# A change to a kernel

A Trainium2 kernel in Tile for eight cores. Each change is traced through the code before it is run; then its result is given, and at the end why.

## The inputs

From the reference program:

~~~python
kernel_name = 'mk_xattn_ffn_d2_seqx_r2_41bdc3'
~~~

The reference program's inputs, by name, type and shape, before any split over the cores:

~~~text
x: bfloat16 [8, 512, 512]
ctx_1024: bfloat16 [8, 512, 512]
L0_xattn_Wq: bfloat16 [512, 512]
L0_xattn_bq: bfloat16 [512]
L0_xattn_Wk: bfloat16 [512, 512]
L0_xattn_bk: bfloat16 [512]
L0_xattn_Wv: bfloat16 [512, 512]
L0_xattn_bv: bfloat16 [512]
L0_xattn_Wo: bfloat16 [512, 512]
L0_xattn_bo: bfloat16 [512]
L0_ffn_Wc: bfloat16 [512, 32, 4]
L0_ffn_bc: bfloat16 [32, 4]
L0_ffn_W1: bfloat16 [32, 4, 512, 32]
L0_ffn_b1: bfloat16 [32, 4, 32]
L0_ffn_W2: bfloat16 [32, 4, 512, 32]
L0_ffn_b2: bfloat16 [32, 4, 512]
L1_xattn_igate_kernel: bfloat16 [1536, 8]
L1_xattn_igate_bias: bfloat16 [8]
L1_xattn_fgate_kernel: bfloat16 [1536, 8]
L1_xattn_fgate_bias: bfloat16 [8]
L1_ffn_W1: bfloat16 [2048, 512]
L1_ffn_b1: bfloat16 [2048]
L1_ffn_W2: bfloat16 [512, 2048]
L1_ffn_b2: bfloat16 [512]
~~~

## The kernel

This version passes the check below.

~~~python
import numpy as np
import concourse.bass as bass
import concourse.tile as tile
from concourse import mybir
from concourse.masks import make_identity
DT = mybir.dt
BF, F32, F16 = DT.bfloat16, DT.float32, DT.float16
A = mybir.ActivationFunctionType
O = mybir.AluOpType
E = mybir.EngineType
X = mybir.AxisListType.X
ALL = ("core_a", "core_b", "hbm")
GROUPS = [list(range(8))]
MAGIC = 12582912.0
HALF = 1536.0
LIMIT = 64.0
TC = 256
NC = 2
def input_shard_spec():
    return {
        "x": (ALL, None, None),
        "ctx_1024": (ALL, None, None),
        "L0_ffn_W1": (ALL, None, None, None),
        "L0_ffn_W2": (ALL, None, None, None),
        "L1_ffn_W1": (ALL, None),
        "L1_ffn_W2": (None, ALL),
    }
def kernel(tc, ins, outs):
    nc = tc.nc
    V, S, P, T_, SY = nc.vector, nc.scalar, nc.gpsimd, nc.tensor, nc.sync
    mmul = T_.matmul
    out = outs[0]
    S.preload_act_table_set("natural_log_exp_and_others")
    from contextlib import ExitStack
    es = ExitStack()
    with es:
        cst = es.enter_context(tc.sbuf_pool(name="cst", bufs=1))
        mm = es.enter_context(tc.tile_pool(name="mm", bufs=8, space=bass.MemoryType.PSUM))
        wk = es.enter_context(tc.sbuf_pool(name="wk", bufs=2))
        one = cst
        def mmt(shape, name, dt=F32):
            return mm.tile(shape, dt, name=name, tag="mm")
        ctx_raw = one.tile([128, 4, 512], BF, name="ctx_raw", tag="q0")
        xr = one.tile([128, 4, 512], BF, name="xr")
        wq = one.tile([128, 4, 512], BF, name="wq", tag="q1")
        wk_ = one.tile([128, 4, 512], BF, name="wk_", tag="q2")
        wv = one.tile([128, 4, 512], BF, name="wv", tag="q3")
        wo = one.tile([128, 4, 512], BF, name="wo")
        def wload(eng, t, w):
            eng.dma_start(out=t[:], in_=w.rearrange("(k p) e -> p k e", p=128))
        w1s = one.tile([128, 2, 512], BF, name="w1s")
        w2s = one.tile([128, 4, 256], BF, name="w2s")
        rows = one.tile([25, 128], BF, name="rows")
        wload(S, ctx_raw, ins["ctx_1024"][0])
        SY.dma_start(out=rows[0:4, :], in_=ins["L0_xattn_bq"][:].rearrange("(k p) -> k p", p=128))
        SY.dma_start(out=rows[4:8, :], in_=ins["L0_xattn_bk"][:].rearrange("(k p) -> k p", p=128))
        SY.dma_start(out=rows[8:24, :], in_=ins["L1_ffn_b1"][:].rearrange("(k p) -> k p", p=128))
        SY.dma_start(out=rows[24:25, :], in_=ins["L0_ffn_bc"][:].rearrange("e s -> (e s)").unsqueeze(0))
        wload(S, wk_, ins["L0_xattn_Wk"][:, :])
        wload(SY, xr, ins["x"][0])
        wload(S, wq, ins["L0_xattn_Wq"][:, :])
        wload(SY, wv, ins["L0_xattn_Wv"][:, :])
        ident = one.tile([128, 128], BF, name="ident")
        make_identity(nc, ident[:])
        def const(name, arr, dt=BF):
            t = one.tile(list(arr.shape), dt, name="c_" + name)
            d = nc.inline_tensor(np.ascontiguousarray(arr, dtype=np.float32), name="k_" + name)
            P.dma_start(out=t[:], in_=d[tuple(slice(None) for _ in arr.shape)])
            return t
        pi = np.arange(128)
        def bcast_row(name, v):
            t = one.tile([128, 512], BF, name=name)
            SY.dma_start(out=t[:], in_=v[:].unsqueeze(0).to_broadcast([128, 512]))
            return t
        bv_b = bcast_row("bv_b", ins["L0_xattn_bv"])
        SY.dma_start(out=w1s[:], in_=ins["L1_ffn_W1"][:].rearrange("(i p) d -> p i d", p=128))
        SY.dma_start(out=w2s[:], in_=ins["L1_ffn_W2"][:].rearrange("(j p) h -> p j h", p=128))
        w1m = one.tile([128, 16, 128], BF, name="w1m", tag="r0")
        w2m = one.tile([128, 16, 128], BF, name="w2m", tag="r1")
        SY.dma_start(out=w2m[:], in_=ins["L0_ffn_W2"][:].rearrange("e s (p j) f -> p (e s) (j f)", j=4))
        SY.dma_start(out=w1m[:], in_=ins["L0_ffn_W1"][:].rearrange("e s (p j) f -> p (e s) (j f)", j=4))
        bo_b = bcast_row("bo_b", ins["L0_xattn_bo"])
        wload(SY, wo, ins["L0_xattn_Wo"][:, :])
        wc = one.tile([128, 4, 128], BF, name="wc")
        SY.dma_start(out=wc[:], in_=ins["L0_ffn_Wc"][:].rearrange("(k p) e s -> p k (e s)", p=128))
        b1m = one.tile([32, 128], BF, name="b1m")
        SY.dma_start(out=b1m[:], in_=ins["L0_ffn_b1"][:].rearrange("e s f -> e (s f)"))
        b2m = one.tile([128, 512], BF, name="b2m")
        SY.dma_start(out=b2m[:], in_=ins["L0_ffn_b2"][:].rearrange("e s d -> (e s) d"))
        gk = one.tile([128, 12, 40], BF, name="gk")
        P.memset(gk[:], 0.0)
        SY.dma_start(out=gk[:, :, 0:8], in_=ins["L1_xattn_igate_kernel"][:].rearrange("(k p) h -> p k h", p=128))
        SY.dma_start(out=gk[:, :, 32:40], in_=ins["L1_xattn_fgate_kernel"][:].rearrange("(k p) h -> p k h", p=128))
        gbi = one.tile([8, 2], BF, name="gbi")
        SY.dma_start(out=gbi[:, 0:1], in_=ins["L1_xattn_igate_bias"][:].unsqueeze(1))
        SY.dma_start(out=gbi[:, 1:2], in_=ins["L1_xattn_fgate_bias"][:].unsqueeze(1))
        b2f_b = bcast_row("b2f_b", ins["L1_ffn_b2"])
        ob32 = const("ob32", (pi[:, None] // 32 == (np.arange(32)[None, :] // 8)))
        identf = const("identf", np.eye(128), F32)
        tie = const("tie", np.broadcast_to(np.linspace(0.0, 1e-6, 32, dtype=np.float32), (128, 32)).copy(), F32)
        blk = np.arange(32)
        selb1 = const("selb1", np.repeat((np.arange(32)[:, None] == blk[None, :]), 32, axis=1).astype(np.float32))
        bmask = const("bmask", (pi[:, None] // 32 == (np.arange(32)[None, :] // 8)))
        ut = np.zeros((128, 1032), np.float32)
        ut[pi, 8 * pi + 8] = 1.0
        utab = const("utab", ut)
        cmask = const("cmask", np.where(pi[:, None] > pi[None, :], -30000.0, 0.0))
        d8 = const("d8", (pi[:, None] % 32 == np.arange(8)[None, :]), F32)
        onesf = one.tile([128, 128], F32, name="onesf")
        V.memset(onesf[:], 1.0)
        ones8 = one.tile([8, 256], F32, name="ones8")
        V.memset(ones8[:], 1.0)
        nln8 = one.tile([128, 1], F32, name="nln8")
        V.memset(nln8[:], -float(np.log(8.0)))
        onesb = one.tile([128, 128], BF, name="onesb")
        V.memset(onesb[:], 1.0)
        onesh = one.tile([128, 1], F16, name="onesh")
        V.memset(onesh[:], 1.0)
        nhalf = one.tile([1, 128], F16, name="nhalf")
        V.memset(nhalf[:], -HALF)
        half = one.tile([128, 1], F32, name="half")
        V.memset(half[:], HALF)
        eps5 = one.tile([128, 1], F32, name="eps5")
        V.memset(eps5[:], 1e-5)
        def cp(e, o, i):
            if e == "v":
                V.tensor_copy(o, i)
            else:
                S.copy(o, i)
        def transp4(dst, src, e):
            ps = mmt([128, 4, 128], "tp", BF)
            for k in range(4):
                T_.transpose(ps[:, k, :], src[:, 128 * k:128 * k + 128], ident[:])
            cp(e, dst, ps[:])
        def layernorm(c, srcs, dst):
            n = len(srcs)
            mv = wk.tile([128, n, 2], F32, name="mv", tag="mv%d" % c, bufs=1)
            for t, s in enumerate(srcs):
                st = wk.tile([128, 6], F32, name="st", tag="st")
                V.bn_stats(st[:], s)
                V.bn_aggr(mv[:, t, :], st[:])
            lv = wk.tile([128, n], F32, name="lv", tag="lv%d" % c, bufs=1)
            rs = wk.tile([128, n], F32, name="rs", tag="rs%d" % c, bufs=1)
            S.activation(lv[:], mv[:, :, 1], A.Ln, bias=eps5[:])
            S.activation(rs[:], lv[:], A.Exp, scale=-0.5)
            for t, s in enumerate(srcs):
                V.tensor_scalar(dst[:, t, :], s, mv[:, t, 0:1], rs[:, t:t + 1], op0=O.subtract, op1=O.mult)
        order = {E.PE, E.DVE, E.Activation}
        ctxT = one.tile([128, 4, 512], BF, name="ctxT")
        cols = one.tile([128, 25], F32, name="cols")
        KT = one.tile([128, 4, 512], BF, name="KT", tag="dc0")
        ksq = one.tile([128, 4, 512], BF, name="ksq", tag="r2")
        kmx = None
        Vaug = one.tile([128, 4, 16, 33], BF, name="Vaug", tag="dc1")
        P.memset(Vaug[:, :, :, 32:33], 1.0)
        def vproj(t):
            ps = mmt([128, 16, 32], "vps")
            for k in range(4):
                mmul(ps[:], lhsT=ctxT[:, k, 128 * t:128 * t + 128], rhs=wv[:, k, :], start=k == 0, stop=k == 3)
            return ps
        def vbias(t, ps):
            V.tensor_tensor(Vaug[:, t, :, 0:32], ps[:], bv_b[:].rearrange("p (h d) -> p h d", d=32), O.add)
        def kproj():
            nonlocal kmx
            for t in range(4):
                transp4(ctxT[:, :, 128 * t:128 * t + 128], ctx_raw[:, t, :], "s")
            colsP = mmt([128, 25], "colsP", BF)
            T_.transpose(colsP[:], rows[:], ident[0:25, 0:25])
            V.tensor_copy(cols[:], colsP[:])
            yield
            for m in range(4):
                ps = mmt([128, 512], "kps")
                for k in range(4):
                    mmul(ps[:], lhsT=wk_[:, k, 128 * m:128 * m + 128], rhs=ctxT[:, k, :], start=k == 0, stop=k == 3)
                S.activation(ksq[:, m, :], ps[:], A.Square, bias=cols[:, 4 + m:5 + m])
                V.tensor_scalar(KT[:, m, :], ps[:], cols[:, 4 + m:5 + m], None, op0=O.add)
                if m % 2:
                    yield
            kmx = normmax(ksq, 512, "kmx")
        scale = 1.0 / float(np.sqrt(32.0))
        def normmax(sq, n, name):
            ps = mmt([128, n], name + "p")
            for hg in range(4):
                mmul(ps[32 * hg:32 * hg + 32, :], lhsT=ob32[:], rhs=sq[:, hg, :], start=True, stop=True, tile_position=(0, 32 * hg))
            m = one.tile([128, 1], F32, name=name)
            V.tensor_reduce(m[:], ps[:], axis=X, op=O.max)
            return m
        QTs, QSs, flags = {}, {}, {}
        def qproj(c):
            xn = wk.tile([128, 2, 512], BF, name="xn", tag="xn%d" % c, bufs=1)
            layernorm(c, [xr[:, 2 * c + t, :] for t in range(2)], xn)
            yield
            xnT = wk.tile([128, 4, TC], BF, name="xnT", tag="xnT%d" % c, bufs=1)
            for t in range(2):
                transp4(xnT[:, :, 128 * t:128 * t + 128], xn[:, t, :], "v")
            yield
            QT = wk.tile([128, 4, TC], BF, name="QT", tag="QT%d" % c, bufs=1)
            qsq = wk.tile([128, 4, TC], BF, name="qsq", tag="xn%d" % c, bufs=1)
            for m in range(4):
                ps = mmt([128, TC], "qps")
                for k in range(4):
                    mmul(ps[:], lhsT=wq[:, k, 128 * m:128 * m + 128], rhs=xnT[:, k, :], start=k == 0, stop=k == 3)
                S.activation(qsq[:, m, :], ps[:], A.Square, bias=cols[:, m:m + 1])
                V.tensor_scalar(QT[:, m, :], ps[:], cols[:, m:m + 1], None, op0=O.add)
            yield
            qmx = normmax(qsq, TC, "qmx%d" % c)
            vp = [vproj(0), vproj(1)] if c == 0 else []
            ind = one.tile([128, 1], BF, name="ind%d" % c)
            V.tensor_scalar(ind[:], qmx[:], kmx[:], (LIMIT / scale) ** 2, op0=O.mult, op1=O.is_gt)
            cnt = mmt([128, 1], "cnt")
            mmul(cnt[:], lhsT=onesb[:], rhs=ind[:], start=True, stop=True)
            sf = one.tile([128, 1], F32, name="sf%d" % c)
            V.tensor_scalar(sf[:], cnt[:], 0.5, None, op0=O.is_lt)
            fl = one.tile([1, 1], DT.int32, name="fl%d" % c)
            V.tensor_scalar(fl[:], cnt[0:1, :], 0.5, None, op0=O.is_gt)
            QS = wk.tile([128, 4, TC], BF, name="QS", tag="xnT%d" % c, bufs=1)
            V.tensor_scalar(QS[:], QT[:], sf[:], None, op0=O.mult)
            QTs[c], QSs[c], flags[c] = QT, QS, fl
            for t, ps in enumerate(vp):
                vbias(t, ps)
        def run(*gens):
            live = [[g, n] for g, n in gens]
            while live:
                for e in list(live):
                    for _ in range(e[1]):
                        if next(e[0], "end") == "end":
                            live.remove(e)
                            break
        xs = one.tile([128, 4, 512], F32, name="xs")
        for t in range(4):
            P.tensor_tensor(xs[:, t, :], xr[:, t, :], bo_b[:], O.add)
        ctxA = one.tile([128, 4, 8, 65], BF, name="ctxA")
        P.memset(ctxA[:, :, :, 64:65], 1.0)
        P.tensor_copy(ctxA[:, :, :, 0:64], ctx_raw[:].rearrange("p t (h d) -> p t h d", d=64))
        Ocs = {}
        def attn(c):
            QS = QSs[c]
            Oc = Ocs[c] = wk.tile([128, 2, 512], BF, name="Oc", tag="Oc%d" % c, bufs=1)
            def values(hg, PT):
                op = mmt([128, 2, 4, 33], "op")
                for t in range(2):
                    for r in range(4):
                        for kt in range(4):
                            mmul(op[:, t, r, :], lhsT=PT[:, r, kt, 128 * t:128 * t + 128],
                                 rhs=Vaug[:, kt, 4 * hg + r, :], start=kt == 0, stop=kt == 3)
                rc = wk.tile([128, 2, 4], F32, name="rc", tag="rc")
                V.reciprocal(rc[:], op[:, :, :, 32])
                V.tensor_tensor(Oc[:, :, 128 * hg:128 * hg + 128].rearrange("p t (r d) -> p t r d", d=32),
                                op[:, :, :, 0:32], rc[:].unsqueeze(3).to_broadcast([128, 2, 4, 32]), O.mult)
            def scores(n):
                hg, kp = n // 2, n % 2
                tl = [mmt([128, 2, TC], "s%d" % r) for r in range(4)]
                for k2 in range(2):
                    kt = 2 * kp + k2
                    for r in range(4):
                        mmul(tl[r][:, k2, :],
                             lhsT=KT[32 * r:32 * r + 32, hg, 128 * kt:128 * kt + 128],
                             rhs=QS[32 * r:32 * r + 32, hg, :], start=True, stop=True)
                return tl
            PTs = {}
            tl = scores(0)
            for n in range(8):
                hg, kp = n // 2, n % 2
                if kp == 0:
                    PTs[hg] = wk.tile([128, 4, 4, TC], BF, name="PT", tag="PT")
                for r in range(4):
                    S.activation(PTs[hg][:, r, 2 * kp:2 * kp + 2, :], tl[r][:], A.Exp, scale=scale)
                if n < 7:
                    tl = scores(n + 1)
                if c == 0 and n < 2:
                    vbias(2 + n, vproj(2 + n))
                if c == 0 and kp == 1:
                    if 0 < hg < 3:
                        load_flag(hg - 1)
                if kp == 0 and hg > 0:
                    values(hg - 1, PTs[hg - 1])
                yield
            values(3, PTs[3])
            yield
        regs = {}
        def load_flag(c):
            regs[c] = nc.values_load(flags[c][0:1, 0:1], min_val=0, max_val=1)
        def exact(c):
            QT, Oc = QTs[c], Ocs[c]
            with tc.If(regs[c] > 0):
                with tc.For_i(0, 4, 1) as hg:
                    for t in range(2):
                        for r in range(4):
                            kh = wk.tile([32, 512], BF, name="kh", tag="q2", bufs=3)
                            V.tensor_copy(kh[:], KT[32 * r:32 * r + 32, bass.ds(hg, 1), :].rearrange("p a b -> p (a b)"))
                            qh = wk.tile([32, 128], BF, name="qh", tag="f1k", bufs=3)
                            V.tensor_copy(qh[:], QT[32 * r:32 * r + 32, bass.ds(hg, 1), 128 * t:128 * t + 128].rearrange("p a b -> p (a b)"))
                            ps = mmt([128, 512], "xs")
                            mmul(ps[:], lhsT=qh[:], rhs=kh[:], start=True, stop=True)
                            nm = wk.tile([128, 2], F32, name="nm", tag="nm")
                            V.tensor_reduce(nm[:, 0:1], ps[:], axis=X, op=O.max)
                            V.tensor_scalar(nm[:, 0:1], nm[:, 0:1], -scale, None, op0=O.mult)
                            pe = wk.tile([128, 512], BF, name="pe", tag="q2", bufs=3)
                            S.activation(pe[:], ps[:], A.Exp, scale=scale, bias=nm[:, 0:1], accum_out=nm[:, 1:2])
                            pet = wk.tile([128, 4, 128], BF, name="pet", tag="q2", bufs=3)
                            transp4(pet[:], pe[:], "v")
                            po = mmt([128, 32], "po")
                            for kt in range(4):
                                mmul(po[:], lhsT=pet[:, kt, :],
                                     rhs=Vaug[:, kt, bass.ds(4 * hg + r, 1), 0:32].rearrange("p a b -> p (a b)"), start=kt == 0, stop=kt == 3)
                            V.reciprocal(nm[:, 1:2], nm[:, 1:2])
                            V.tensor_scalar(Oc[:, t, bass.ds(128 * hg + 32 * r, 32)], po[:], nm[:, 1:2], None, op0=O.mult)
        def oproj(c):
            Oc = Ocs[c]
            OT = wk.tile([128, 4, TC], BF, name="OT", tag="xnT%d" % c, bufs=1)
            for t in range(2):
                transp4(OT[:, :, 128 * t:128 * t + 128], Oc[:, t, :], "v")
            yield
            for t in range(2):
                ps = mmt([128, 512], "ops")
                for k in range(4):
                    mmul(ps[:], lhsT=OT[:, k, 128 * t:128 * t + 128], rhs=wo[:, k, :], start=k == 0, stop=k == 3)
                V.tensor_tensor(xs[:, 2 * c + t, :], ps[:], xs[:, 2 * c + t, :], O.add)
                yield
        def gather(every, mine):
            with tc.collective(replica_groups=GROUPS, shared_outs=[every], sems=1) as cc:
                (recv,) = cc.sems
                cc.remote_dma_broadcast_einops(every, mine, remote_sem=recv, repeat="R p f -> S p R f")
                cc.wait_inc(recv, 16, acquire=[every])
        W = {}
        def prep():
            part = one.tile([128, 2], F32, name="part")
            part_all = one.tile([128, 8, 2], F32, name="part_all")
            V.tensor_reduce(part[:, 0:1], w1s[:].rearrange("p a b -> p (a b)"), axis=X, op=O.add, apply_absolute_value=True)
            V.tensor_reduce(part[:, 1:2], w2s[:].rearrange("p a b -> p (a b)"), axis=X, op=O.add, apply_absolute_value=True)
            gather(part_all[:], part[:])
            yield
            w1a = one.tile([128, 8, 2048], BF, name="w1a", tag="w1a")
            w1o = one.tile([128, 4, 16, 32], BF, name="w1o", tag="r2")
            w2o = one.tile([128, 4, 16, 32], BF, name="w2o", tag="r3")
            P.tensor_copy(w1o[:], w1m[:].rearrange("p e (j f) -> p j e f", j=4))
            P.tensor_copy(w2o[:], w2m[:].rearrange("p e (j f) -> p j e f", j=4))
            gather(w1a[:], w1o[:].rearrange("p j e f -> p (j e f)"))
            yield
            yield
            w2t = one.tile([128, 4, 512], BF, name="w2t", tag="r0")
            for b in range(4):
                ps = mmt([128, 4, 128], "w2p", BF)
                for j in range(4):
                    T_.transpose(ps[:, j, :], w2o[:, j, 4 * b:4 * b + 4, :].rearrange("p e f -> p (e f)"), ident[:])
                V.tensor_copy(w2t[:, b, :].rearrange("p (q j) -> p j q", j=4), ps[:])
            w2a = one.tile([128, 8, 2048], BF, name="w2a", tag="w2a")
            gather(w2a[:], w2t[:].rearrange("p a b -> p (a b)"))
            yield
            psum2 = one.tile([128, 2], F32, name="psum2")
            V.tensor_reduce(psum2[:], part_all[:].rearrange("p r c -> p c r"), axis=X, op=O.add)
            wsp = mmt([128, 2], "wsp")
            mmul(wsp[:], lhsT=onesf[:], rhs=psum2[:], start=True, stop=True)
            ws = one.tile([128, 2], F32, name="ws")
            V.tensor_scalar(ws[:], wsp[:], 1.0 / (2048 * 512), 1e-5, op0=O.mult, op1=O.max)
            nws = one.tile([128, 2], F32, name="nws")
            V.tensor_scalar(nws[:], ws[:], -1.0, None, op0=O.mult)
            iws = one.tile([128, 2], F32, name="iws")
            V.reciprocal(iws[:], ws[:])
            ws127 = one.tile([128, 2], F32, name="ws127")
            V.tensor_scalar(ws127[:], ws[:], 1.0 / 127.0, None, op0=O.mult)
            yield
            def ternary(src, i, name):
                tm = one.tile([128, 1024], F32, name="tern", tag="r1")
                tq = src
                V.tensor_scalar(tq, src, ws[:, i:i + 1], nws[:, i:i + 1], op0=O.min, op1=O.max)
                V.tensor_scalar(tm[:], tq, iws[:, i:i + 1], MAGIC, op0=O.mult, op1=O.add)
                V.tensor_scalar(tq, tm[:], MAGIC, None, op0=O.subtract)
                return tq
            t1 = ternary(w1s[:].rearrange("p a b -> p (a b)"), 0, "t1q")
            yield
            t2 = ternary(w2s[:].rearrange("p a b -> p (a b)"), 1, "t2q")
            yield
            f1t = one.tile([128, 4, 256], BF, name="f1t", tag="r2")
            for i in range(2):
                ps = mmt([128, 4, 128], "f1p", BF)
                for k in range(4):
                    T_.transpose(ps[:, k, :], t1[:, 512 * i + 128 * k:512 * i + 128 * k + 128], ident[:])
                V.tensor_copy(f1t[:, :, 128 * i:128 * i + 128], ps[:])
            yield
            f2t = one.tile([128, 2, 512], F16, name="f2t", tag="r3")
            for i in range(2):
                ps = mmt([128, 4, 128], "f2p", BF)
                for j in range(4):
                    T_.transpose(ps[:, j, :], t2[:, 256 * j + 128 * i:256 * j + 128 * i + 128], ident[:])
                V.tensor_copy(f2t[:, i, :], ps[:].rearrange("p j q -> p (j q)"))
            W.update(w1a=w1a, w2a=w2a, f1t=f1t, f2t=f2t, ws=ws)
        def moe(c):
            xn = wk.tile([128, 2, 512], BF, name="xn2", tag="xn%d" % c, bufs=1)
            layernorm(c, [xs[:, 2 * c + t, :] for t in range(2)], xn)
            yield
            xnT = wk.tile([128, 4, TC], BF, name="xnT2", tag="xnT%d" % c, bufs=1)
            for t in range(2):
                transp4(xnT[:, :, 128 * t:128 * t + 128], xn[:, t, :], "v")
            yield
            lp = mmt([128, 8, 32], "lp")
            for k in range(4):
                mmul(lp[:], lhsT=wc[:, k, :], rhs=xnT[:, k, :], start=k == 0, stop=k == 3)
            L = wk.tile([128, 8, 32], F32, name="L", tag="f1k", bufs=3)
            V.scalar_tensor_tensor(L[:], lp[:], cols[:, 24:25], tie[:].unsqueeze(1).to_broadcast([128, 8, 32]), op0=O.add, op1=O.add)
            mx = wk.tile([128, 8], F32, name="mx", tag="mx%d" % c, bufs=1)
            V.tensor_reduce(mx[:], L[:], axis=X, op=O.max)
            pT = wk.tile([128, TC], BF, name="pT", tag="pT%d" % c, bufs=1)
            V.tensor_tensor(pT[:].rearrange("p (n t) -> p n t", t=32), L[:], mx[:].unsqueeze(2).to_broadcast([128, 8, 32]), O.is_equal)
            yield
            pp = mmt([128, 2, 128], "pp", BF)
            for t in range(2):
                T_.transpose(pp[:, t, :], pT[:, 128 * t:128 * t + 128], ident[:])
            perm = wk.tile([128, 2, 128], BF, name="perm", tag="perm%d" % c, bufs=1)
            V.tensor_copy(perm[:], pp[:])
            yield
            if c:
                yield from after(("moe", 0))
            gT = [one.tile([128, 2, 128, 8], BF, name="gT0", tag="q0"), one.tile([128, 2, 128, 8], BF, name="gT1", tag="q1")]
            for jp in range(2):
                tl = [mmt([128, 512], "g%d" % r) for r in range(4)]
                for j2 in range(2):
                    for t in range(2):
                        for r in range(4):
                            mmul(tl[r][:, (2 * j2 + t) * 128:(2 * j2 + t) * 128 + 128],
                                 lhsT=xn[32 * r:32 * r + 32, t, bass.ds(2 * jp + j2, 128, step=4)],
                                 rhs=perm[32 * r:32 * r + 32, t, :], start=True, stop=True)
                for r in range(4):
                    cp("s" if r == 0 or (c == 1 and r == 2) else "v",
                       gT[jp][:, :, :, bass.ds(r, 2, step=4)].rearrange("p j e t -> p j t e"),
                       tl[r][:].rearrange("p (j t e) -> p j t e", j=2, t=2))
                yield
            w1a, w2a = W["w1a"], W["w2a"]
            inner = wk.tile([128, 32, 32], BF, name="inner", tag="inner", bufs=1)
            for hb in range(2):
                ps = mmt([128, 16, 32], "inp")
                mmul(ps[:], lhsT=b1m[:], rhs=selb1[:, 512 * hb:512 * hb + 512], start=True, stop=False)
                for b16 in range(16):
                    b = 16 * hb + b16
                    w1v = w1a[:, b // 4, :].rearrange("p (j b f) -> p j b f", j=4, b=4)
                    for j in range(4):
                        mmul(ps[:, b16, :], lhsT=w1v[:, j, b % 4, :],
                             rhs=gT[j // 2][:, j % 2, 4 * b:4 * b + 4, :], start=False, stop=j == 3 and b16 == 15)
                V.scalar_tensor_tensor(inner[:, 16 * hb:16 * hb + 16, :], ps[:], 0.0,
                                       bmask[:].unsqueeze(1).to_broadcast([128, 16, 32]), op0=O.max, op1=O.mult)
                yield
            if c:
                ffn_weights()
            PB = one.tile([128, 8, TC], BF, name="PB", tag="q2")
            for g2 in range(4):
                ps = mmt([128, 2, TC], "pbp")
                for g in range(2):
                    for n in range(8):
                        o = 128 * (2 * g2 + g) - n + 8
                        mmul(ps[:, g, 32 * n:32 * n + 32], lhsT=utab[:, o:o + 128],
                             rhs=pT[:, 32 * n:32 * n + 32], start=True, stop=True)
                S.copy(PB[:, 2 * g2:2 * g2 + 2, :], ps[:])
                if g2 % 2:
                    yield
            Ra = [one.tile([128, 4, 512], BF, name="Ra%d" % z, tag="q%d" % z) for z in range(2)]
            for g in range(8):
                ps = mmt([128, 512], "rp")
                for q in range(4):
                    b = 4 * g + q
                    mmul(ps[32 * q:32 * q + 32, :], lhsT=inner[:, b, :],
                         rhs=w2a[:, b // 4, 512 * (b % 4):512 * (b % 4) + 512], start=True, stop=True,
                         tile_position=(0, 32 * q))
                cp("v" if g % 2 else "s", Ra[g // 4][:, g % 4, :], ps[:])
                if g % 2:
                    yield
            for t in range(2):
                yp = mmt([128, 512], "yp")
                mmul(yp[:], lhsT=pT[:, 128 * t:128 * t + 128], rhs=b2m[:], start=True, stop=False)
                for g in range(8):
                    mmul(yp[:], lhsT=PB[:, g, 128 * t:128 * t + 128], rhs=Ra[g // 4][:, g % 4, :], start=False, stop=g == 7)
                V.tensor_tensor(xs[:, 2 * c + t, :], yp[:], xs[:, 2 * c + t, :], O.add)
                yield
        GL = one.tile([128, 512], BF, name="GL")
        P.memset(GL[:], 0.0)
        P.memset(GL[64:72, :], 1.0)
        P.memset(GL[96:104, :], 1.0)
        GB = one.tile([128, TC], BF, name="GB")
        P.memset(GB[:], 0.0)
        P.memset(GB[0:8, :], 1.0)
        P.memset(GB[32:40, :], 1.0)
        gb = one.tile([8, 2], F32, name="gb")
        Fc = one.tile([8, 512], F32, name="Fc")
        Mc = one.tile([8, 512], F32, name="Mc")
        def mlstm(c):
            sl = slice(TC * c, TC * c + TC)
            qn = wk.tile([128, 2, 512], BF, name="qn", tag="xn%d" % c, bufs=1)
            layernorm(c, [xs[:, 2 * c + t, :] for t in range(2)], qn)
            yield
            qT = wk.tile([128, 4, TC], BF, name="qT", tag="xnT%d" % c, bufs=1)
            for t in range(2):
                transp4(qT[:, :, 128 * t:128 * t + 128], qn[:, t, :], "v")
            yield
            gp = mmt([40, TC], "gp")
            for n, k in enumerate((4, 5, 6, 7, 8, 9, 10, 11, 0, 1, 2, 3)):
                mmul(gp[:], lhsT=gk[:, k, :], rhs=qT[:, k, :] if k < 4 else ctxT[:, k % 4, sl], start=n == 0, stop=n == 11)
            if c == 0:
                V.tensor_copy(gb[:], gbi[:])
            def s8(name):
                return wk.tile([8, TC], F32, name=name, tag=name, bufs=1)
            fg, ig, ab, ex = (s8("g_" + q) for q in ("fg", "ig", "ab", "ex"))
            ln, lf, av = ab, ex, fg
            V.tensor_scalar(fg[:], gp[32:40, :], gb[:, 1:2], None, op0=O.add)
            V.tensor_scalar(ig[:], gp[0:8, :], gb[:, 0:1], None, op0=O.add)
            S.activation(ab[:], fg[:], A.Abs)
            S.activation(ex[:], ab[:], A.Exp, scale=-1.0)
            S.activation(ln[:], ex[:], A.Ln, bias=1.0)
            V.scalar_tensor_tensor(lf[:], fg[:], 0.0, ln[:], op0=O.min, op1=O.subtract)
            V.tensor_tensor_scan(Fc[:, sl], ones8[:], lf[:], 0.0 if c == 0 else Fc[:, TC * c - 1:TC * c], op0=O.mult, op1=O.add)
            V.tensor_tensor(av[:], ig[:], Fc[:, sl], O.subtract)
            V.tensor_tensor_scan(Mc[:, sl], av[:], av[:], -1e30 if c == 0 else Mc[:, TC * c - 1:TC * c], op0=O.max, op1=O.max)
            mt = ig
            V.tensor_tensor(mt[:], Fc[:, sl], Mc[:, sl], O.add)
            V.tensor_copy(GL[0:8, sl], av[:])
            V.tensor_tensor(GL[32:40, sl], av[:], GL[0:8, sl], O.subtract)
            nh = wk.tile([8, TC], BF, name="nh", tag="nh", bufs=1)
            V.tensor_scalar(nh[:], Mc[:, sl], -1.0, None, op0=O.mult)
            V.tensor_copy(GB[64:72, :], nh[:])
            V.scalar_tensor_tensor(GB[96:104, :], Mc[:, sl], -1.0, nh[:], op0=O.mult, op1=O.subtract)
            yield
            GR = one.tile([128, 8, TC], BF, name="GR", tag="q3")
            for h in range(8):
                (P if h >= 4 else V).tensor_scalar(GR[:, h, :], GB[:], d8[:, h:h + 1], None, op0=O.mult)
            yield
            mp = mmt([128, 2, 8], "mp")
            for t in range(2):
                T_.transpose(mp[:, t, :], mt[:, 128 * t:128 * t + 128], identf[0:8, 0:8])
            em = wk.tile([128, 2, 8], F32, name="em", tag="em%d" % c, bufs=1)
            V.tensor_scalar(em[:], mp[:], -1.0, 20.0, op0=O.mult, op1=O.min)
            S.activation(em[:], em[:], A.Exp)
            def blocks():
                off = 0
                for J in range(2 * c + 2):
                    i0 = 128 if J == 2 * c + 1 else 0
                    yield J, i0, TC - i0, off
                    off += TC
            yield
            for h2 in range(0, 8, 2):
                Cs = []
                for h in (h2, h2 + 1):
                    pr = slice(64 * (h % 2), 64 * (h % 2) + 64)
                    nb = 1 + c
                    ld = [mmt([128, 512], "ld") for _ in range(nb)]
                    qk = [mmt([128, 512], "qk") for _ in range(nb)]
                    for J, i0, w, off in blocks():
                        b_, o0 = off // 512, off % 512
                        mmul(ld[b_][:, o0:o0 + w], lhsT=GL[:, 128 * J:128 * J + 128], rhs=GR[:, h, i0:i0 + w], start=True, stop=J < 2 * c)
                        if J >= 2 * c:
                            mmul(ld[b_][:, o0:o0 + 128], lhsT=ident[:], rhs=cmask[:], start=False, stop=True)
                        mmul(qk[b_][:, o0:o0 + w], lhsT=ctxT[pr, h // 2, 128 * J:128 * J + 128], rhs=qT[pr, h // 2, i0:i0 + w], start=True, stop=True)
                    DC = one.tile([128, 2, 2, 512], BF, name="DC", tag="dc%d" % (h % 2))
                    D, C = DC[:, 0], DC[:, 1]
                    Cs.append(C)
                    for b_ in range(nb):
                        w = 384 if b_ == nb - 1 else 512
                        S.activation(D[:, b_, 0:w], ld[b_][:, 0:w], A.Exp, bias=nln8[:])
                        V.tensor_tensor(C[:, b_, 0:w], qk[b_][:, 0:w], D[:, b_, 0:w], O.mult)
                    yield
                u = mmt([128, 2, 2, 65], "u")
                for t in range(2):
                    js = [b for b in blocks() if b[0] <= 2 * c + t]
                    for a in range(2):
                        C = Cs[a]
                        for n, (J, i0, w, off) in enumerate(js):
                            bank, o0 = off // 512, off % 512
                            o0 += 128 * t - i0
                            mmul(u[:, t, a, :], lhsT=C[:, bank, o0:o0 + 128], rhs=ctxA[:, J, h2 + a, :], start=n == 0, stop=n == len(js) - 1)
                sq = wk.tile([128, 2, 2, 64], F32, name="sq", tag="f1k", bufs=3)
                S.activation(sq[:], u[:, :, :, 0:64], A.Square)
                ss = wk.tile([128, 2, 2], F32, name="ss", tag="ss")
                V.tensor_reduce(ss[:], sq[:], axis=X, op=O.add)
                n1 = wk.tile([128, 2, 2], F32, name="n1", tag="n1")
                S.activation(n1[:], u[:, :, :, 64], A.Abs)
                V.tensor_tensor(n1[:], n1[:], em[:, :, h2:h2 + 2], O.max)
                V.tensor_scalar(n1[:], n1[:], 1e-6, 1e-3, op0=O.add, op1=O.mult)
                V.tensor_tensor(n1[:], n1[:], n1[:], O.mult)
                V.scalar_tensor_tensor(ss[:], ss[:], 1.0 / 64.0, n1[:], op0=O.mult, op1=O.add)
                S.activation(ss[:], ss[:], A.Ln)
                S.activation(ss[:], ss[:], A.Exp, scale=-0.5)
                hx = wk.tile([128, 2, 2, 64], F32, name="hx", tag="f1k", bufs=3)
                V.tensor_tensor(hx[:], u[:, :, :, 0:64], ss[:].unsqueeze(3).to_broadcast([128, 2, 2, 64]), O.mult)
                xv = xs[:, 2 * c:2 * c + 2, 64 * h2:64 * h2 + 128]
                P.tensor_tensor(xv, xv, hx[:].rearrange("p t h d -> p t (h d)"), O.add)
                yield
        def ffn(c):
            ws = W["ws"]
            sc = wk.tile([128, 2, 4], F32, name="sc", tag="sc%d" % c, bufs=1)
            xq = wk.tile([128, 2, 512], BF, name="xq", tag="xn%d" % c, bufs=1)
            lnf = one.tile([128, 2, 512], F32, name="lnf", tag="q2")
            layernorm(c, [xs[:, 2 * c + t, :] for t in range(2)], lnf)
            for t in range(2):
                xv = lnf[:, t, :]
                V.tensor_reduce(sc[:, t, 0:1], xv, axis=X, op=O.max, apply_absolute_value=True)
                V.tensor_scalar(sc[:, t, 0:1], sc[:, t, 0:1], 1e-5, 1.0 / 127.0, op0=O.max, op1=O.mult)
                V.reciprocal(sc[:, t, 1:2], sc[:, t, 0:1])
                V.tensor_tensor(sc[:, t, 2:3], sc[:, t, 0:1], ws[:, 0:1], O.mult)
                tm = wk.tile([128, 512], F32, name="tq", tag="tq")
                V.tensor_scalar(tm[:], xv, sc[:, t, 1:2], MAGIC, op0=O.mult, op1=O.add)
                V.tensor_scalar(xq[:, t, :], tm[:], MAGIC, sc[:, t, 2:3], op0=O.subtract, op1=O.mult)
                xv = xs[:, 2 * c + t, :]
                P.tensor_tensor(xv, xv, b2f_b[:], O.add)
            f1a, f2a = W["f1a"], W["f2a"]
            yield
            xqT = wk.tile([128, 4, TC], BF, name="xqT", tag="xnT%d" % c, bufs=1)
            for t in range(2):
                transp4(xqT[:, :, 128 * t:128 * t + 128], xq[:, t, :], "v")
            G = [wk.tile([128, 8, TC], F32, name="G%d" % z, tag="PT") for z in range(2)]
            yield
            am = wk.tile([128, 2, TC], F32, name="am", tag="am", bufs=1)
            def gv(h2):
                return G[h2 // 4][:, 2 * (h2 % 4):2 * (h2 % 4) + 2, :]
            for h2 in range(8):
                ps = mmt([128, 2, TC], "hps")
                for i in range(2):
                    for k in range(4):
                        mmul(ps[:, i, :], lhsT=f1a[:, h2, 256 * k + 128 * i:256 * k + 128 * i + 128], rhs=xqT[:, k, :], start=k == 0, stop=k == 3)
                for i in range(2):
                    S.activation(gv(h2)[:, i, :], ps[:, i, :], A.Gelu, bias=cols[:, 8 + 2 * h2 + i:9 + 2 * h2 + i])
                if h2 % 2:
                    z = h2 // 2
                    V.tensor_reduce(am[:, min(z, 1), :], G[z // 2][:, 4 * (z % 2):4 * (z % 2) + 4, :].rearrange("p h t -> p t h"),
                                    axis=X, op=O.max, apply_absolute_value=True)
                    if z:
                        V.tensor_tensor(am[:, 0, :], am[:, 0, :], am[:, 1, :], O.max)
            mp = mmt([128, 2, 128], "amp")
            for t in range(2):
                T_.transpose(mp[:, t, :], am[:, 0, 128 * t:128 * t + 128], identf[:])
            hs = wk.tile([128, 2, 2], F32, name="hs", tag="hs%d" % c, bufs=1)
            V.tensor_reduce(hs[:, :, 0], mp[:], axis=X, op=O.max)
            V.tensor_scalar(hs[:, :, 0], hs[:, :, 0], 1e-5, 1.0 / 127.0, op0=O.max, op1=O.mult)
            V.reciprocal(hs[:, :, 1], hs[:, :, 0])
            rb = mmt([128, 2, 128], "rb")
            for t in range(2):
                dg = wk.tile([128, 128], F32, name="dg", tag="f1k", bufs=3)
                V.tensor_scalar(dg[:], identf[:], hs[:, t, 1:2], None, op0=O.mult)
                mmul(rb[:, t, :], lhsT=onesf[:], rhs=dg[:], start=True, stop=True)
            rbs = wk.tile([128, TC], F32, name="rbs", tag="rbs", bufs=1)
            V.tensor_copy(rbs[:], rb[:].rearrange("p a b -> p (a b)"))
            V.tensor_scalar(hs[:, :, 0], hs[:, :, 0], ws[:, 1:2], None, op0=O.mult)
            yield
            if c == 0:
                cp_ = mmt([1, 512], "cs")
                for k in range(16):
                    mmul(cp_[:], lhsT=onesh[:], rhs=f2a[:, k // 2, 512 * (k % 2):512 * (k % 2) + 512], start=k == 0, stop=k == 15)
                cs = one.tile([1, 512], F16, name="cs")
                V.tensor_copy(cs[:], cp_[:])
                W["cs"] = cs
            Q = [one.tile([128, 8, TC], F16, name="Q%d" % z, tag="q%d" % z) for z in range(2)]
            for h2 in range(8):
                tm = wk.tile([128, 2, TC], F32, name="tg", tag="tq")
                (P if h2 % 3 == 1 else V).tensor_tensor(tm[:], gv(h2), rbs[:].unsqueeze(1).to_broadcast([128, 2, TC]), O.mult)
                S.activation(Q[h2 // 4][:, 2 * (h2 % 4):2 * (h2 % 4) + 2, :], tm[:], A.Identity, bias=half[:])
                if c == 0 and h2 % 4 == 3:
                    yield
            ot = wk.tile([128, 2, 512], BF, name="ot", tag="Oc%d" % c, bufs=1)
            for t in range(2):
                op = mmt([128, 512], "fo")
                for h2 in range(8):
                    for i in range(2):
                        mmul(op[:], lhsT=Q[h2 // 4][:, 2 * (h2 % 4) + i, 128 * t:128 * t + 128], rhs=f2a[:, h2, 512 * i:512 * i + 512],
                             start=h2 == 0 and i == 0, stop=False)
                    if c == 0 and h2 % 4 == 3:
                        yield
                mmul(op[:], lhsT=nhalf[:], rhs=W["cs"][:], start=False, stop=True)
                V.scalar_tensor_tensor(ot[:, t, :], op[:], hs[:, t, 0:1], xs[:, 2 * c + t, :], op0=O.mult, op1=O.add)
                ev = W["eva"][:, 2 * c + t]
                gather(ev, ot[:, t, :])
                for q in range(4):
                    (SY if q % 2 else S).dma_start(
                        out=out[2 * q:2 * q + 2, TC * c + 128 * t:TC * c + 128 * t + 128, :].rearrange("q p d -> p q d"),
                        in_=ev[:, 2 * q:2 * q + 2, :])
            yield
        def ffn_weights():
            fa = one.tile([128, 2, 8, 1024], BF, name="fa", tag="w1a")
            f1a, f2a = fa[:, 0], fa[:, 1].bitcast(F16)
            gather(f1a, W["f1t"][:].rearrange("p a b -> p (a b)"))
            gather(fa[:, 1], W["f2t"][:].bitcast(BF).rearrange("p a b -> p (a b)"))
            W.update(f1a=f1a, f2a=f2a)
        done = set()
        def after(what):
            while what not in done:
                yield
        def chunk(c):
            if c:
                yield from second
            exact(c)
            yield from oproj(c)
            yield from moe(c)
            done.add(("moe", c))
            if c:
                yield from after(("mlstm", 0))
            yield from mlstm(c)
            done.add(("mlstm", c))
            if c == 0:
                yield from after(("moe", 1))
                W["eva"] = one.tile([128, 4, 8, 512], BF, name="eva", tag="w2a")
            yield from ffn(c)
        with tc.manual_schedule(engines=order):
            run((kproj(), 1), (qproj(0), 1))
            first, q1, pr = attn(0), qproj(1), prep()
            next(first)
            next(q1)
            next(pr)
        run((first, 1), (q1, 1), (pr, 1))
        second = attn(1)
        next(second)
        next(second)
        with tc.manual_schedule(engines={E.PE}):
            run((chunk(0), 1), (chunk(1), 1))
~~~

## The check

Each version is built for the chip and then run in the instruction-level simulator with its race detector on. The run must end, and the outputs must be finite and agree with the reference within bounds. A version can fail by a data race, a semaphore race, a deadlock, NaN or inf, wrong values, a read of memory that it has not written, or a refusal by the build. The simulator fills memory that was never written with NaN and refuses most reads of bytes that still belong to an earlier tile. Tile gives a tile its slot at its first write; tiles of one tag take their slots in the order in which the code first writes them, while other ready work may be reordered; a deadlock over slots is found when the kernel is built.

## Change 1, to the kernel above

~~~diff
--- before.py
+++ after.py
@@ -704,5 +704,5 @@
         second = attn(1)
         next(second)
         next(second)
-        with tc.manual_schedule(engines={E.PE}):
+        with tc.manual_schedule(engines=order):
             run((chunk(0), 1), (chunk(1), 1))
~~~

### Trace

1. The diff has one hunk. `manual_schedule(engines={E.PE})` becomes `manual_schedule(engines=order)`, with `order = {E.PE, E.DVE, E.Activation}`. It covers `run((chunk(0), 1), (chunk(1), 1))`. No shape, tag, index, operand or semaphore line changes; VectorE and ScalarE instructions there now keep code order, as TensorE's did.

2. What could that break? A fixed code order always respects data dependences, since each reader stands after its writer. The exception is slots: if a tile's first write stands in code before the last access to the slot's previous tile, PE-only ordering may let a VectorE or ScalarE access slip forward, and full ordering may not. So the interleaving must be run.

3. Rounds, chunk 0 first in each.
 - Chunk 0: 1 to 3 `exact`/`oproj`, 4 layernorm, 5 `xnT2`, 6 `lp`/`L`/`pT`, 7 `perm`, 8-9 `gT`, 10-11 `inner`, 12-13 `PB`, 14-17 `Ra`, 18-19 `yp`, 20-36 `mlstm(0)`, 37 on `ffn(0)`.
 - Chunk 1: 1-7 the rest of `attn(1)` (two of nine steps were taken), 8-10 `exact`/`oproj`, 11-14 up to `perm`, then `after(("moe", 0))` until 20. After that come 20-21 `gT`, 22-23 `inner`, 24-25 `PB`, 26-29 `Ra`, 30-31 `yp`, then waiting until 37, when `mlstm(1)` starts.

4. PSUM tag `mm`, 8 slots: can a ninth tile be requested with eight still unread in code order? `tl = scores(n + 1)` leaves 4 tiles live across a yield in rounds 1-6. Beside them chunk 0 takes at most short-lived `tp`, `ops`, `xs`, `po`, `lp`. `gT` takes 4 at round 8, when `attn(1)` has ended with none held. In `mlstm(1)`, `nb = 2` gives 2 `ld` and 2 `qk`, read before the yield; `ffn(0)` holds only one `fo` across its yields. The peak stays below 8.

5. Constant-pool tags.
 - q0: `gT0` is read by round 11, `Ra0` written at 14 and read to 19, chunk 1's `gT0` first written at 20, its `Ra0` at 26 and read to 31, `Q0` at 40.
 - q1 follows the same pattern.
 - q2: `PB` 12-19, then 24-31, then `lnf` at 37.
 - q3: `wv` is finished in attention 0, `GR` at 23 and again at 40, after `mlstm(0)` ends at 36.
 - dc0/dc1: `KT` and `Vaug` are last read at round 8, `DC` first written at 25.

 None overlaps.

6. Work-pool tags.
 - `inner`: 10-17 then 22.
 - `PT`, two slots: `values(hg - 1, ...)` follows the next group's first write, so two are live and two exist; `G` comes at 38.
 - `g_*`, `nh`: 22-24 then 39.
 - `f1k`, 3 slots: `L`, `sq`, `hx`, `dg` each die within their own step.
 - `xn0`: `xn2` is read through 9, `qn` written at 20, `xq` at 37.
 - `xnT0`: `qT` is read to about 35, `xqT` written at 38.

 This closes too.

7. `exact` with `tc.If` and `For_i`: per trip `kh`, `pe`, `pet` share three `q2` slots and are used in order. `regs` come from `load_flag(0)` and `load_flag(1)`, issued in `attn(0)` at n = 3 and n = 5, outside the changed block. Its code order is sound.

8. ScalarE also issues DMAs: `(SY if q % 2 else S).dma_start(` reads `ev` after `gather(ev, ot[:, t, :])`. Now later `mlstm(1)` activations stay behind it. Can cores wait for each other? The gather needs each core's `ot`, written by VectorE earlier in code, from activations also earlier. All cores run the same order, so no sender needs work behind the blocked DMA. The cost is a stall. A collective under `order` already occurs at `next(pr)`, where the gather of `part_all` is traced.

9. `ffn_weights` writes `fa` into `w1a` at round 24, after the last `w1a` matmul at 23; `eva` takes `w2a` at 44, after its last read at 29. GpSimd's half of `GR` and the `xs` updates remain ordered by tracked dependences, and the Trainium skill's warning that engines need waits is met by generated semaphores.

10. The riskiest place is the ScalarE output DMA waiting on peers; the line order `ot` before `gather` before `dma_start` closes it. No slot cycle was found, values are untouched, and the forecast is a pass, with mild doubt about unseen scheduler behaviour.

Verdict before the run: it passes the check (chance of passing: 84 in 100).

### Result

The version deadlocked.

~~~text
concourse.bass_interp.DeadlockException: Deadlock detected!
Tile xs_911 (needed by I-894, BassTileConditionalBlock from kernel.py::285) is waiting for a slot of tag 'mm' of pool 'mm' (bufs=8); only 4 of that tag's slots are held (by s0_880, s1_881, s2_882, s3_883), but this control-flow block can't start until as many are free as its body uses.
Tile fa_2278 (needed by I-2279, InstRemoteDMABroadcastHostgenTriggerAnt from kernel.py::321) is waiting for a slot of tag 'w1a' of pool 'cst' (bufs=1); all of that tag's slots are held by w1a_455.
If the tiles on a line above must be live at the same time, raise bufs= for their tag or give some of them another tag.
Core 0, ins I-1109, InstMatmult from kernel.py::133 deadlocked waiting for instruction I-956, InstTensorScalarPtr from kernel.py::307 to complete in instruction I-1109
Core 0, ins I-1109, InstMatmult from kernel.py::133 deadlocked waiting for instruction I-931, InstTensorScalarPtr from kernel.py::307 to complete in instruction I-1109
Core 0, ins I-1109, InstMatmult from kernel.py::133 deadlocked waiting for instruction I-894, BassTileConditionalBlock from kernel.py::285 to start in instruction I-1109
Core 0, ins I-1109, InstMatmult from kernel.py::133 deadlocked waiting for instruction I-1101, InstMatmult from kernel.py::304 to start in instruction I-1109
Core 0, ins I-1110, InstMatmult from kernels/kernel.
~~~

## Trying a fix

The message's first line says that the conditional block I-894, the `tc.If` of `exact`, needs more `mm` slots than the four left free; `s0_880` to `s3_883` hold the other four. Two `next(second)` calls come before the region, so `scores(2)` of `attn(1)` is written while its `A.Exp` readers come with the next step. Round 1 traces `exact(0)` before that step. Ordering `E.PE` alone let those readers pass the block. `engines=order` puts the ScalarE readers behind the block, which waits for the slots they would free. The `fa_2278` line is likely a consequence, since `w1a_455` has readers behind the block; the last printed line is cut. The repair must leave no score tile pending at `exact(0)`. Starting `attn(1)` inside the region, after that block, does so and keeps full ordering. `exact(1)` follows the end of `second` and needs no change.

~~~diff
--- before.py
+++ after.py
@@ -703,6 +703,4 @@
         run((first, 1), (q1, 1), (pr, 1))
         second = attn(1)
-        next(second)
-        next(second)
         with tc.manual_schedule(engines=order):
             run((chunk(0), 1), (chunk(1), 1))
~~~

At `exact(0)` every earlier `mm` tile now has its readers earlier in code. Attention 1 takes rounds 1 to 9, and `exact(1)` moves to round 10, when chunk 0 holds no PSUM tile. At round 8 four score tiles stand beside four `g` tiles: eight of eight slots, with no ninth. Chunk 1 still reaches `perm` by round 16, before its gate at 20, so later tags keep their order. An unseen control-block or scheduler rule is the remaining risk. Chance of passing: 85 in 100.

The patched version passed the check.

The run confirms that, with `attn(1)` started inside the region, the block gets its slots; the patched version was not run on a chip. The patch cures the fault and keeps `engines=order`. It gives up the two attention steps traced before `exact(0)`. "The repair must leave no score tile pending at `exact(0)`" is too strong: a body of `exact` that requests at most four `mm` tiles would fit beside the score tiles.

## Why change 1 failed

The rule comes from the message: a control-flow block starts only when as many slots of a tag are free as its body uses. In `exact`, the Python loops over `t` and `r` write eight passes into the body of the `For_i`, and each pass requests three tiles, `ps`, the `tp` tile of `transp4`, and `po`: 24 requests on a tag of 8. The slots that the body uses are not these 24, since the patched version passed with the same body: they are at most the eight of the tag, and by the message more than the four that were free. Before the change only TensorE was held to code order, so the exponentials that free the score tiles could be placed ahead of the block.

On a chip. The build stops while the instructions are being ordered, so no program exists and nothing reaches a chip.

The trace in hindsight. Step 4 went wrong. It saw that four score tiles stay live across a yield, then set beside them "at most short-lived `tp`, `ops`, `xs`, `po`", as if the tiles inside `tc.If` took slots one after another. Step 7 visited the block and closed with "Its code order is sound" without counting its `mm` requests. Step 4's "The peak stays below 8" and step 10's "No slot cycle was found" rest on that omission and are false; step 10 also took the ScalarE output DMA for the riskiest place.

Step 2 had posed the right question, a first write standing before the last access to the slot's earlier tile, but no later step applied it to a whole control-flow block. The printed code gives the material: two `next(second)` calls before the last `run`, `exact(c)` first in `chunk(0)` once its `if c:` is skipped, and three `mm` tiles per pass of `exact`, one of them requested inside `transp4`. That an `If` is scheduled as one unit is documented behaviour of Tile; the slot condition is taken from the message.

In step 6, `G` is only requested at 38; its first write, which takes the slot, falls in round 39, and nothing turns on it. Step 9's order for `fa` holds, but it could not help once the block was stuck.

To carry over. When a change pins more engines to code order, take, for each tag, the slots that the body of a control-flow block uses as a whole, which reuse keeps to at most the tag's `bufs`, and add the tiles that the body does not use, that are live at that point and whose readers the order holds behind the block. For a tag whose tiles in the body are all requested there, as `mm` in `exact`, the sum must not exceed `bufs`.
